# A change to a kernel

A Trainium2 kernel in raw Bass for eight cores. Each change is traced through the code before it is run; then its result is given, and at the end why.

## The inputs

The reference program's inputs, by name, type and shape, before any split over the cores:

~~~text
L0_attn_hidden_states: float32 [1, 8192, 2048]
L0_attn_Wq: float32 [2048, 2048]
L0_attn_Wk: float32 [2048, 2048]
L0_attn_Wv: float32 [2048, 2048]
L0_attn_Wo: float32 [2048, 2048]
L0_attn_bo: float32 [2048]
L0_ffn_w1: float32 [5632, 2048]
L0_ffn_w2: float32 [5632, 2048]
L0_ffn_w3: float32 [2048, 5632]
~~~

## The kernel

This version passes the check below. Parts that the changes do not touch are left out, as marked.

~~~python
import numpy as np
import ml_dtypes
from collections import namedtuple
import concourse.bass as bass
import concourse.mybir as mybir
from concourse.bass_utils import run_bass_kernel_spmd
F32 = mybir.dt.float32
BF16 = mybir.dt.bfloat16
I16 = mybir.dt.int16
AF = mybir.ActivationFunctionType
ALU = mybir.AluOpType
AX = mybir.AxisListType
BF16NP = ml_dtypes.bfloat16
NCORES = 8
T = 1024
S = 8192
D = 2048
FF = 5632
NFC = 44
NDC = 16
NPAIR = 15
NABS = 50
NBLK = 14
CSH = 20.0
NEG = -1.0e9
EPS_LN = 1.0e-5
EPS_Q = 1.0e-8
SWAP = [i ^ 16 for i in range(32)]
Step = namedtuple("Step", "n p qc kt o masked run i last")
Group = namedtuple("Group", "kind p part index")
def plan():
    steps, runs, base = [], [], []
    def add_run(p, qc, kts):
        r = len(runs)
        for i, kt in enumerate(kts):
            d = kt - (qc * 4 if p == 15 else 4 + qc * 4)
            diag = 0 <= d < 4 and not (p == 15 and kt >= 8)
            steps.append(Step(len(steps), p, qc, kt, d * 128 if diag else 0, diag,
                              r, i, i == len(kts) - 1))
        runs.append((p, qc, len(steps) // 2 - 1))
# ... lines 41 to 68 left out
    before, rest = groups[:nbefore], groups[nbefore:]
    points = [(0.0, 0.0), (4.0, 3.2)] + [(base[p] + 2.2, 10.0 * p + 6.0) for p in range(1, 14)]
    points.append((base[14] + 6.0, float(len(rest))))
    def made(b):
        for (b0, g0), (b1, g1) in zip(points, points[1:]):
            if b <= b1:
                return g0 + (g1 - g0) * (b - b0) / (b1 - b0)
        return float(len(rest))
# ... lines 77 to 83 left out
    def turn(kind, x, *blocks):
        for h, b in enumerate(blocks):
            turns.setdefault(b, []).append((kind, x, h))
# ... lines 87 to 89 left out
    for p in range(NPAIR):
        at = []
# ... lines 92 to 99 left out
                turn("g", x, *b)
        elif p < 13:
            t = 4 * p + 4
            if p == 1:
                at += [(3, "stat", t), (4, "stat", t + 1), (9, "stat", t + 2),
                       (11, "stat", t + 3), (12, "norm", t), (14, "norm", t + 1),
                       (17, "norm", t + 2), (19, "norm", t + 3)]
                b = base[1] + 15
            else:
                at += [(4, "stat", t + 2), (6, "stat", t + 3), (7, "stat", t),
                       (8, "stat", t + 1), (11, "norm", t), (13, "norm", t + 1),
                       (14, "norm", t + 2), (16, "norm", t + 3)]
                b = base[p] + 12
            for k in range(4):
                turn("g", t + k, b + 2 * k, b + 2 * k + 1)
        sums = {0: (), 1: ((6, 4), (10, 4), (13, 4)), 6: (), 7: (),
                9: ((1, 4), (3, 4), (5, 4), (10, 4)),
                13: [(i, k % 2) for k, i in enumerate((4, 5, 6, 7, 8, 10, 11, 12))],
                14: [(i, k % 2) for k, i in enumerate((1, 3, 5, 7))]}
        for p1 in (10, 11, 12):
            sums[p1] = ((14, 0), (17, 1))
        for i, k in sums.get(p, ((1, 4), (3, 4), (5, 4), (10, 4), (12, 4))):
            at.append((i, "abs", na))
            room[na] = k
            na += 1
        at.sort(key=lambda u: u[0])
        for i, kind, x in at:
            back.setdefault(base[p] + i, []).append((kind, x))
    assert na == NABS
    return steps, runs, base, before, rest, share, done, back, room, turns
STEPS, RUNS, BASE, BEFORE, REST, SHARE, DONE, BACK, ROOM, TURN = plan()
NBLOCK = len(STEPS) // 2
NITER = NBLOCK + 5
PLACE = {}
NEXT = {}
# ... lines 135 to 140 left out
AFAR = [u for n in range(BASE[8], NITER) for u in BACK.get(n, []) if u[0] == "abs"][0]
GROUPS = BEFORE + REST
DONEAT = {g[:3]: b for b, gs in DONE.items() for g in gs}
ABSAT = {x: b for b, us in BACK.items() for kind, x in us if kind == "abs"}
TURNAT = {u: (b, i) for b, us in TURN.items() for i, u in enumerate(us)}
FIND = {g[:3]: g for g in GROUPS}
MIDDLE = [min(lo + 8, hi) for lo, hi in SHARE]
for (kind, x, h), (b, i) in TURNAT.items():
    assert i < 2 and (kind == "l" or x < 4 or b > DONEAT["vg", x // 4 - 1, 0])
LASTG = {qc: r for r, (p, qc, e) in enumerate(RUNS) if p == 15}
FIRSTG = {qc: r for r, (p, qc, e) in reversed(list(enumerate(RUNS))) if p == 15}
def late():
    at = {}
# ... lines 154 to 165 left out
LATE = late()
WORDER = [x for b in sorted(LATE) for kind, x in LATE[b] if kind == "wo"]
PORDER = [x for x in WORDER if x != 14] + [14]
class Engine:
    def __init__(self):
        self.last = None
class Count:
    def __init__(self, sem, name, table, engine=None):
        self.sem, self.name, self.table, self.engine = sem, name, table, engine
        self.n = 0
    def up(self, step=None, by=1):
        self.n += by
        if step is not None:
            self.table[self.name, step] = self.n
        if self.engine is not None:
            self.engine.last = (self.sem, self.n)
        return self.sem, by
    def at(self, step):
        if "complete" in self.table:
            return self.sem, self.table[self.name, step]
        return self.sem, 1
def build_nc(table):
    nc = bass.Bass(target_bir_lowering=False, dynamic_dma_scratch_size=4096)
    d_xhal = nc.dram_tensor("x_hal", [1536, D], F32, kind="ExternalInput")
    d_xg = nc.dram_tensor("x_glob", [S, D], F32, kind="ExternalInput")
    d_wq = nc.dram_tensor("wq_t", [16, 128, D], F32, kind="ExternalInput")
    d_wk = nc.dram_tensor("wk_t", [16, 128, D], F32, kind="ExternalInput")
    d_wv = nc.dram_tensor("wv_t", [16, 128, D], F32, kind="ExternalInput")
    d_wo = nc.dram_tensor("wo_t", [16, 128, D], F32, kind="ExternalInput")
    d_bo = nc.dram_tensor("bo_bc", [128, D], F32, kind="ExternalInput")
    d_w1 = nc.dram_tensor("w1_t", [NFC, 128, D], F32, kind="ExternalInput")
    d_w2 = nc.dram_tensor("w2_t", [NFC, 128, D], F32, kind="ExternalInput")
    d_w3 = nc.dram_tensor("w3_t", [NFC, 128, D], F32, kind="ExternalInput")
    d_cl = nc.dram_tensor("cos_loc", [128, 1536], BF16, kind="ExternalInput")
    d_sl = nc.dram_tensor("sin_loc", [128, 1536], BF16, kind="ExternalInput")
    d_cg = nc.dram_tensor("cos_glob", [128, S], BF16, kind="ExternalInput")
    d_sg = nc.dram_tensor("sin_glob", [128, S], BF16, kind="ExternalInput")
    d_msk = nc.dram_tensor("triangle", [128, 256], BF16, kind="ExternalInput")
    d_bl = nc.dram_tensor("bias_loc", [128, 24], F32, kind="ExternalInput")
    d_bg = nc.dram_tensor("bias_glob", [128, 128], F32, kind="ExternalInput")
    d_id = nc.dram_tensor("identb", [128, 128], BF16, kind="ExternalInput")
    d_y = nc.dram_tensor("y", [T, D], F32, kind="ExternalOutput")
    d_r1 = nc.dram_tensor("r1", [T, D], F32, kind="Internal")
    from contextlib import ExitStack
    es = ExitStack()
    with es:
        E = es.enter_context
        AB = E(nc.sbuf_tensor("AB", [128, 45056], BF16))
        XA = E(nc.sbuf_tensor("XA", [128, 24576], BF16))
        MID = E(nc.sbuf_tensor("MID", [128, 16384], BF16))
        WQS = E(nc.sbuf_tensor("WQS", [128, 8192], BF16))
        XS = E(nc.sbuf_tensor("XS", [128, 2048], F32))
        AUX = E(nc.sbuf_tensor("AUX", [128, 7168], BF16))
        XL2 = E(nc.sbuf_tensor("XL2", [128, 2048], BF16))
        EXT = E(nc.sbuf_tensor("EXT", [128, 3072], BF16))
        BIA = E(nc.sbuf_tensor("BIA", [128, 152], F32))
        IDE = E(nc.sbuf_tensor("IDE", [128, 128], BF16))
        TRI = E(nc.sbuf_tensor("TRI", [128, 256], BF16))
        ONB = E(nc.sbuf_tensor("ONB", [128, 64], BF16))
        STT = E(nc.sbuf_tensor("STT", [128, 24], F32))
        SM = E(nc.sbuf_tensor("SM", [128, 32], F32))
        BNL = E(nc.sbuf_tensor("BNL", [128, 48], F32))
        AS = E(nc.sbuf_tensor("AS", [128, 88], F32))
        AB32 = AB.bitcast(F32)
        XA32 = XA.bitcast(F32)
        MID32 = MID.bitcast(F32)
# ... lines 232 to 236 left out
        KG = lambda kt: AB[:, 16384 + kt * 128:16384 + (kt + 1) * 128]
        KGB = lambda kt: AB[:, 16384 + kt * 128:16384 + kt * 128 + 512]
        VG = lambda kt: AB[:, 24576 + kt * 128:24576 + (kt + 1) * 128]
        GAO = lambda qc: AB32[:, 16384 + qc * 1024:16384 + qc * 1024 + 512]
        GAD = lambda qc: AB32[:, 16384 + qc * 1024 + 512:16384 + qc * 1024 + 1024]
# ... lines 242 to 245 left out
        QL = lambda p, c0, c1: MID[:, p % 2 * 1024 + c0:p % 2 * 1024 + c1]
        QGL = lambda c0, c1: EXT[:, c0:c1]
        KL = lambda p, c0, c1: MID[:, 2048 + p % 2 * 1536 + c0:2048 + p % 2 * 1536 + c1]
        VL = lambda p, kt: MID[:, 7168 + p % 2 * 1536 + kt * 128:7296 + p % 2 * 1536 + kt * 128]
        EX = lambda n: MID[:, 10240 + n % 4 * 1024:11264 + n % 4 * 1024]
        EX3 = lambda n: EX(n).rearrange("p (h q) -> p h q", h=2)
        XLT3 = lambda x: XLT[x % 2].rearrange("p (h c) -> p h c", h=2)
        XLT = [MID[:, 14336:16384], XL2[:]]
        WQ, WK, WV = WQS[:, 0:2048], WQS[:, 2048:4096], WQS[:, 4096:6144]
        WKG, WVG = WQS[:, 6144:8192], AB[:, 14336:16384]
        WQG = AB[:, 4096:6144]
        CG, SG = EXT[:, 1024:1536], EXT[:, 1536:2048]
        T1, T2 = MID[:, 6144:6656], MID[:, 6656:7168]
        REC = EXT32[:, 1024:1536]
        CL = lambda c0, c1: AUX[:, 4096 + c0:4096 + c1]
        SL = lambda c0, c1: AUX[:, 5632 + c0:5632 + c1]
        RUNBUF = [(AB32[:, 15360:15872], AB32[:, 15872:16384]),
                  (AB32[:, 10240:10752], AB32[:, 14336:14848]),
                  (MID32[:, 1792:2304], MID32[:, 4352:4864])]
        def runbuf(r):
            slot = [p for p in range(NPAIR) if BASE[p] <= RUNS[r][2]][-1]
            return RUNBUF[0 if slot < 10 else 1 if slot < 14 else 2]
        AVS = lambda r: runbuf(r)[0]
        SWP = lambda r: runbuf(r)[1]
        TRI3 = TRI[:].rearrange("p (h q) -> p h q", h=2)
        halves = lambda x: x.rearrange("p (h c) -> p h c", h=2)
        pairs2, pairs3 = AB32[:, 3072:5120], AB32[:, 5120:7168]
        keys = halves(AB32[:, 8192:16384])
        pstage = [halves(XS[:, 0:2048]), halves(AUX32[:, 0:2048]), halves(pairs2),
                  halves(pairs3)]
        def stage(u):
            k = PLACE[u]
            if u[0] == "stat":
                p = u[1] // 4 - 1
            else:
                p = [p for p in range(NPAIR) if ABSAT[u[1]] >= BASE[p]][-1]
            if k == 4:
                return halves(AB32[:, 10240:12288]) if p < 6 else keys[:, :, 1024:2048]
            if k == 2 and p >= 6:
                return keys[:, :, 0:1024]
            if k == 3 and p >= 10:
                return keys[:, :, 1024:2048]
            return pstage[k]
# ... lines 289 to 292 left out
        RG = lambda m: STT[:, 2 + m:3 + m]
        ASR = lambda m: STT[:, 5 + m:6 + m]
        GL = lambda m: STT[:, 8 + m:9 + m]
        SH = lambda tc: STT[:, 16 + tc:17 + tc]
        SX = lambda x, i: SM[:, x % 4 * 8 + i:x % 4 * 8 + i + 1]
        S4 = lambda pp, i: SM[:, pp * 16 + i:pp * 16 + i + 1]
        ONE = EXT32[:, 1024:1152]
        def wo_t(i):
            if i < 4:
                return AB[:, 36864 + i * 2048:36864 + (i + 1) * 2048]
            if i < 8:
                return XA[:, (i - 4) * 2048:(i - 3) * 2048]
            return AB[:, 16384 + (i - 8) * 2048:16384 + (i - 7) * 2048]
        BOBC = AUX32[:, 0:2048]
        APJ = lambda par: XA32[:, 4096 + par * 2048:6144 + par * 2048]
        X4 = lambda par: XA32[:, 8192 + par * 2048:10240 + par * 2048]
        XN = AB[:, 32768:34816]
# ... lines 310 to 313 left out
        WST = lambda k: XS[:, 0:2048] if k == 0 else XA32[:, (k - 1) * 2048:k * 2048]
        AW = lambda k: XA32[:, 6144 + k * 2048:8192 + k * 2048]
        QI = lambda k: (AUX[:, 4096:6144] if k == 0 else AUX[:, 0:2048]).bitcast(I16)
# ... lines 317 to 321 left out
        TMPO = AUX32[:, 3072:3584]
        BST = XA32[:, 11264:11456]
        def acc3(tc, c):
            if c < 2:
                return MID32[:, tc * 1024 + c * 512:tc * 1024 + (c + 1) * 512]
            return WQS32[:, tc * 512:(tc + 1) * 512]
        pSA = E(nc.psum_tensor("pSA", [128, 1024], F32))
        pSB = E(nc.psum_tensor("pSB", [128, 1024], F32))
        pAV = E(nc.psum_tensor("pAV", [128, 512], F32))
        pDN = E(nc.psum_tensor("pDN", [128, 512], F32))
        pG = E(nc.psum_tensor("pG", [128, 512], F32))
        pT = E(nc.psum_tensor("pT", [128, 1024], BF16))
# ... lines 334 to 341 left out
        def sem(name):
            return E(nc.semaphore(name))
        ET, EV, EA = Engine(), Engine(), Engine()
# ... lines 345 to 347 left out
        dcount = lambda name: Count(sem(name), name, table)
# ... lines 349 to 352 left out
        v_nrm, v_gam, v_tr, v_wo = (vcount("v_nrm"), vcount("v_gam"), vcount("v_tr"),
                                    vcount("v_wo"))
        v_r1, v_xn, v_q, v_hid = vcount("v_r1"), vcount("v_xn"), vcount("v_q"), vcount("v_hid")
        v_acc, v_out = vcount("v_acc"), vcount("v_out")
        a_ln, a_exp, a_val, a_den = (acount("a_ln"), acount("a_exp"), acount("a_val"),
                                     acount("a_den"))
        a_gam, a_wo, a_sig, a_out = (acount("a_gam"), acount("a_wo"), acount("a_sig"),
                                     acount("a_out"))
        a_tr = acount("a_tr")
        p_msk = dcount("p_msk")
        l_c, l_cl = dcount("l_c"), dcount("l_cl")
        l_p = [dcount("l_p%d" % k) for k in range(4)]
        l_s = [dcount("l_s%d" % k) for k in range(5)]
        l_wqkv = [dcount("l_wq"), dcount("l_wk"), dcount("l_wv")]
        l_wg = [dcount("l_wgq"), dcount("l_wgk"), dcount("l_wgv")]
        l_swp = dcount("l_swp")
        l_cg, l_bo, l_id = dcount("l_cg"), dcount("l_bo"), dcount("l_id")
        l_wo = [dcount("l_wo%d" % k) for k in range(8)]
        l_x4 = [dcount("l_x40"), dcount("l_x41")]
        l_w12 = [dcount("l_w12%d" % k) for k in range(4)]
        l_aw = [dcount("l_aw%d" % k) for k in range(3)]
        l_w3 = [dcount("l_w30"), dcount("l_w31")]
        l_r1 = [dcount("l_r10"), dcount("l_r11")]
        s_r1 = [dcount("s_r10"), dcount("s_r11")]
        s_o = [dcount("s_o0"), dcount("s_o1")]
        block = E(nc.Block())
        def kt0(g):
            return (g.p + 2) * 4
        def normed(tt):
            return (a_ln if tt < 8 and tt % 2 else v_ln).at(("xlt", "l", tt))
        def left(r):
            return v_nrm.at(r if RUNS[r][0] == 15 else ("left", r))
        def chains(b):
            return [(r, p, qc) for r, p, qc in ended(b) if p < 15 or r == LASTG[qc]]
        def ended(b):
            return [(r, p, qc) for r, (p, qc, e) in enumerate(RUNS) if e + 2 == b]
        def wbuf(n):
            return 0 if n < 4 else n % 4
        def wprev(n):
            if n in (5, 6, 7):
                return None
            return n - 1 if n < 5 else n - 4
# ... lines 395 to 400 left out
        def up_bank(g):
            return banks[up_at[g] % 8]
        def beside(n):
            if n < 4:
                return []
            if n < NFC:
                k = n - 4
                left = 2 * NFC - NABS
                lo, hi = [min(left, (left * x + 34) // 35) for x in (k, k + 1)]
                return [(1, NABS - NFC + j) for j in range(lo, hi)]
            k = n - NFC
            lo, hi = [min(NFC, (44 * x + 38) // 39) for x in (k, k + 1)]
            return [(2, j) for j in range(lo, hi)]
# ... lines 414 to 431 left out
        def _(t):
# ... lines 433 to 492 left out
            def values(*block):
                for s in block:
                    n, p, kt = s.n, s.p, s.kt
                    if s.i == 0 and s.run:
                        t.wait_ge(*left(s.run - 1))
                        if RUNS[s.run - 1][0] < 15:
                            t.wait_ge(*a_den.at(("left", s.run - 1)))
                    if kt % 4 == 0 or s.i == 0:
                        if p < 15:
                            t.wait_ge(*a_val.at(FIND["v", p, kt // 4]))
                        else:
                            t.wait_ge(*a_val.at(FIND["vg", kt // 4 - 2, 0]))
                    t.wait_ge(*(p_msk.at(n) if s.masked else a_exp.at(n)))
                    w = VG(kt) if p == 15 else VL(p, kt)
                    for h in range(2):
                        t.matmul(pAV[h * 64:h * 64 + 64, s.o:512], w[:, h * 64:h * 64 + 64],
                                 EX(n)[:, h * 512 + s.o:h * 512 + 512],
                                 start=(s.i == 0), stop=s.last, tile_position=(0, h * 64))
                for s in block:
                    for h in range(2):
                        c = h * 64 + s.i % 2 * 32
                        if s.i == 1 and s.o:
                            t.matmul(pDN[c:c + 32, :], ONB[:, 32:64],
                                     EX(s.n - 1)[:, h * 512:h * 512 + 512],
                                     start=True, stop=False, tile_position=(0, c))
                        i = t.matmul(pDN[c:c + 32, s.o:512], ONB[:, 0:32],
                                     EX(s.n)[:, h * 512 + s.o:h * 512 + 512],
                                     start=(s.i == 0 or s.i == 1 and s.o == 0),
                                     stop=block[1].last, tile_position=(0, c))
                i.then_inc(*t_av.up(s.n // 2))
            def turned(b, i):
                u = TURN[b][i]
                x, h = u[1], u[2]
                t.wait_ge(*v_ln.at(("xlt",) + u[:2]))
                t.wait_ge(*a_exp.at(2 * b + i))
                for k in range(8):
                    m = t.transpose(pS16[i][:, k * 128:(k + 1) * 128],
                                    XLT[x % 2][:, (h * 8 + k) * 128:(h * 8 + k + 1) * 128],
                                    IDE[:])
                m.then_inc(*t_tr.up(u))
            def turn_whole(tt):
                t.wait_ge(*normed(tt))
                if tt >= 2:
                    t.wait_ge(*a_tr.at(("l", tt - 2)))
                for k in range(16):
                    i = t.transpose(pS16[tt % 2][:, k * 128:(k + 1) * 128],
                                    XLT[tt % 2][:, k * 128:(k + 1) * 128], IDE[:])
                i.then_inc(*t_tr.up(("l", tt)))
# ... lines 541 to 566 left out
            def transposes2(tc):
                for rnd, dst in ((0, pG16), (1, pT)):
                    t.wait_ge(*v_xn.at(tc))
                    if tc:
                        t.wait_ge(*v_tr.at(("f", tc - 1, rnd)))
                    for k in range(8):
                        i = t.transpose(dst[:, k * 128:(k + 1) * 128],
                                        XN[:, (rnd * 8 + k) * 128:(rnd * 8 + k + 1) * 128],
                                        IDE[:])
                    i.then_inc(*t_tr.up(("f", tc, rnd)))
            def wo_product(g, pc):
                tc, hs = divmod(g, 4)
                return t.matmul(banks[g % 6], attn_fm(pc)[:, tc * 128:(tc + 1) * 128],
                                wo_t(pc)[:, hs * 512:(hs + 1) * 512],
                                start=(pc == PORDER[0]), stop=(pc == PORDER[15]))
            t.wait_ge(*left(len(RUNS) - 1))
            t.wait_ge(*a_den.at(("left", len(RUNS) - 1)))
            for i, pc in enumerate(PORDER):
                if i == 0 or WORDER.index(pc) // 2 != WORDER.index(PORDER[i - 1]) // 2:
                    t.wait_ge(*l_wo[WORDER.index(pc) // 2].at("all"))
                if pc == 14:
                    t.wait_ge(*v_nrm.at(len(RUNS) - 1))
                for g in range(6):
                    m = wo_product(g, pc)
                    if i == 15:
                        m.then_inc(*t_wo.up(g))
            t.wait_ge(*v_gam.at(("sum", 0)))
            t.matmul(pG[:, 0:1], ONE, ASR(0), start=True, stop=True).then_inc(*t_gam.up(0))
            for g in range(6, 32):
                t.wait_ge(*v_wo.at(("add", g - 6)))
                for pc in PORDER:
                    m = wo_product(g, pc)
# ... lines 599 to 603 left out
            def consumed(i):
                n, th = up_order[i]
                if n == "gamma":
                    return a_gam.at(th)
                return a_sig.at((n, th)) if n < NFC else v_hid.at((n, th))
            t.wait_ge(*v_tr.at(("f", 3, 1)))
            for i, (n, th) in enumerate(up_order):
                if i < 6:
                    t.wait_ge(*v_wo.at(("add", 26 + (i + 4) % 6)))
                if i == 2:
                    transposes2(6)
# ... lines 615 to 620 left out
                if n == "gamma":
                    t.wait_ge(*v_gam.at(("sum", th)))
                    t.matmul(banks[i % 8][:, 0:1], ONE, ASR(th), start=True,
                             stop=True).then_inc(*t_gam.up(th))
                    continue
                t.wait_ge(*v_q.at(n))
# ... lines 627 to 663 left out
        def _(v):
            def stat(src, key):
                x = key[1]
                for c in range(4):
                    i = v.bn_stats(bnl(x % 2)[:, c * 6:(c + 1) * 6],
                                   src[:, c // 2, c % 2 * 512:c % 2 * 512 + 512])
                i.then_inc(*v_ln.up())
                v.wait_ge(*EV.last)
                v.bn_aggr(SM[:, x % 4 * 8:x % 4 * 8 + 2], bnl(x % 2)).then_inc(
                    *v_ln.up(("var",) + key))
                if key[0] == "l" and x < 8 and x % 2:
                    v.wait_ge(*EV.last)
                    v.tensor_scalar(SX(x, 4), SX(x, 0), -1.0, None,
                                    ALU.mult).then_inc(*v_ln.up(("mean",) + key))
            def norm(src, key):
                x = key[1]
                v.wait_ge(*a_ln.at(("rstd",) + key))
                v.tensor_scalar(XLT3(x), src, SX(x, 0), SX(x, 3), ALU.subtract,
                                ALU.mult).then_inc(*v_ln.up(("xlt",) + key))
            def rope(g):
# ... lines 684 to 700 left out
                src = pF[g.index % 2]
                v.wait_ge(*EV.last)
                v.tensor_tensor(T2, src, sin, ALU.mult).then_inc(*v_rope.up())
                v.tensor_tensor(T1, src, cos, ALU.mult).then_inc(*v_rope.up(("raw", g)))
                v.wait_ge(*EV.last)
                v.stream_shuffle(T2, T2, SWAP).then_inc(*v_rope.up())
                v.wait_ge(*EV.last)
                v.tensor_tensor(dst, T1, T2, ALU.add).then_inc(
                    *v_rope.up(("out", g.kind, g.p, g.part)))
            def absum(src, col, ready, key, axes=AX.X):
                v.wait_ge(*ready)
                v.tensor_reduce(AS[:, col:col + 1], src, axes, ALU.add,
                                apply_absolute_value=True).then_inc(*v_abs.up(key))
            def abs_total(m):
                c0 = 44 if m == 1 else 0
                v.wait_ge(*EV.last)
                v.tensor_reduce(ASR(m), AS[:, c0:c0 + 44], AX.X,
                                ALU.add).then_inc(*v_gam.up(("sum", m)))
            def leave(r, p, qc):
                v.wait_ge(*t_av.at(RUNS[r][2]))
                if p < 15:
                    v.wait_ge(*EV.last)
                    v.tensor_copy(AVS(r), pAV[:]).then_inc(*v_nrm.up(("left", r)))
                    return
                if r == FIRSTG[qc]:
                    v.tensor_copy(GAO(qc), pAV[:]).then_inc(*v_nrm.up())
                    v.tensor_copy(GAD(qc), pDN[:]).then_inc(*v_nrm.up(r))
                else:
                    v.wait_ge(*EV.last)
                    v.tensor_tensor(GAO(qc), GAO(qc), pAV[:], ALU.add).then_inc(*v_nrm.up())
                    v.tensor_tensor(GAD(qc), GAD(qc), pDN[:], ALU.add).then_inc(*v_nrm.up(r))
            v.memset(ONB[:, 0:32], 1.0).then_inc(*v_gam.up())
            v.memset(ONB[:, 32:64], 0.0).then_inc(*v_gam.up())
            v.memset(EPSC, EPS_LN).then_inc(*v_gam.up())
            v.memset(EPS8, EPS_Q).then_inc(*v_gam.up("ones"))
            def local_stat(tt):
                v.wait_ge(*l_p[tt % 4].at(tt))
                stat(pstage[tt % 4], ("l", tt))
            def local_norm(tt):
                if tt == 11:
                    v.wait_ge(*t_tr.at(("l", 9, 1)))
                elif tt >= 2:
                    v.wait_ge(*t_tr.at(("l", tt - 2)))
                norm(pstage[tt % 4], ("l", tt))
            for tt in range(12):
                if tt >= 4 and tt < 12 and (tt - 4) % 2 and tt - 4 < 8:
# ... lines 747 to 759 left out
            for b in range(NITER):
# ... lines 761 to 765 left out
                for kind, x in BACK.get(b, []):
                    if kind == "abs":
                        absum(stage((kind, x)), x, l_s[PLACE[kind, x]].at((kind, x)), x, AX.XY)
                    elif kind == "lnorm":
                        local_norm(x)
                    elif kind == "stat":
                        v.wait_ge(*l_s[PLACE[kind, x]].at((kind, x)))
                        stat(stage((kind, x)), ("g", x))
                    else:
                        v.wait_ge(*t_tr.at(("g", x - 2, 1) if x >= 2 else ("l", x + 10, 1)))
                        norm(stage(("stat", x)), ("g", x))
                for r, p, qc in chains(b - 2):
                    v.wait_ge(*a_den.at(r))
                    v.tensor_tensor(attn(p, qc), AVS(r) if p < 15 else GAO(qc), REC,
                                    ALU.mult).then_inc(*v_nrm.up(r if p < 15 else ("g", qc)))
                for r, p, qc in chains(b - 1):
                    v.wait_ge(*l_swp.at(r))
                    v.wait_ge(*EV.last)
                    v.tensor_tensor(REC, REC if p < 15 else GAD(qc), SWP(r),
                                    ALU.add).then_inc(*v_nrm.up(("sum", r)))
            v.wait_ge(*EV.last)
            v.memset(ONE, 1.0).then_inc(*v_gam.up())
            abs_total(0)
            def quantise(src, m, tmp, dst, key, free):
                v.wait_ge(*EV.last)
                v.tensor_scalar(tmp, src, RG(m), -1.0, ALU.mult,
                                ALU.max).then_inc(*v_q.up(("staged", key)))
                if free is not None:
                    v.wait_ge(*free)
                v.wait_ge(*EV.last)
                v.tensor_scalar(dst, tmp, 1.0, None, ALU.min).then_inc(*v_q.up(key))
            def quant12(n):
                v.wait_ge(*l_w12[wbuf(n)].at(n))
                if n in (0, NFC):
                    v.wait_ge(*a_gam.at(n // NFC))
                quantise(WST(wbuf(n)), n // NFC, QI(n % 2 if n >= 4 else 0), w12q(n), n,
                         t_up.at((n - 4, 1)) if n >= 4 else None)
            def add_bias(tc, hs):
                g = tc * 4 + hs
                pp = tc % 2
                v.wait_ge(*t_wo.at(g))
                v.wait_ge(*EV.last)
                v.scalar_tensor_tensor(
                    APJ(pp)[:, hs * 512:(hs + 1) * 512], banks[g % 6], 1.0,
                    BOBC[:, hs * 512:(hs + 1) * 512], ALU.mult, ALU.add,
                    accum_out=S4(pp, hs)).then_inc(*v_wo.up(("add", g)))
            def ap_mean(tc):
                pp = tc % 2
                v.wait_ge(*EV.last)
                v.tensor_reduce(S4(pp, 4), SM[:, pp * 16:pp * 16 + 4], AX.X,
                                ALU.add).then_inc(*v_wo.up())
                v.wait_ge(*EV.last)
                v.tensor_scalar(S4(pp, 5), S4(pp, 4), -1.0 / D, None,
                                ALU.mult).then_inc(*v_wo.up(("mean", tc)))
            def r1_tile(tc):
                pp = tc % 2
                v.wait_ge(*a_wo.at(("rstd", tc)))
                v.wait_ge(*EV.last)
                v.wait_ge(*l_x4[pp].at(tc))
                v.scalar_tensor_tensor(X4(pp), APJ(pp), S4(pp, 8), X4(pp),
                                       ALU.mult, ALU.add,
                                       accum_out=S4(pp, 10)).then_inc(*v_r1.up(tc))
                v.tensor_scalar(SH(tc), S4(pp, 5), S4(pp, 8), None,
                                ALU.mult).then_inc(*v_r1.up())
                v.wait_ge(*EV.last)
                v.tensor_scalar(S4(pp, 11), S4(pp, 10), -1.0 / D, None,
                                ALU.mult).then_inc(*v_r1.up(("mean", tc)))
            def xn_tile(tc):
                pp = tc % 2
                v.wait_ge(*a_wo.at(("rstd2", tc)))
                v.wait_ge(*EV.last)
                if tc:
                    v.wait_ge(*t_tr.at(("f", tc - 1, 1)))
                v.tensor_scalar(XN, X4(pp), S4(pp, 11), S4(pp, 14), ALU.add,
                                ALU.mult).then_inc(*v_xn.up(tc))
            def xln2_tile(tc):
                for rnd, src in ((0, pG16), (1, pT)):
                    v.wait_ge(*t_tr.at(("f", tc, rnd)))
                    v.wait_ge(*EV.last)
                    v.tensor_copy(mid3[:, rnd * 8:(rnd + 1) * 8, tc * 128:(tc + 1) * 128],
                                  src[:]).then_inc(*v_tr.up(("f", tc, rnd)))
# ... lines 847 to 869 left out
            def hidden(n, th):
                h = hid(n - NFC)[:, th * 512:(th + 1) * 512]
                v.wait_ge(*t_up.at((n, th)))
                v.wait_ge(*a_sig.at((n - NFC, th)))
                v.tensor_tensor(h, up_bank((n, th)), h, ALU.mult).then_inc(*v_hid.up((n, th)))
# ... lines 875 to 916 left out
            for c in range(3):
# ... lines 918 to 920 left out
                for tc in range(0, 8, 2):
                    v.wait_ge(*t_dn.at((c, 7 if c == 2 else tc)))
                    v.wait_ge(*EV.last)
                    v.tensor_copy(acc3(tc, c), banks[tc][:]).then_inc(*v_acc.up((c, tc)))
                while done < (place[c + 1, 3] + 1 if c < 2 else len(units)):
                    quant3(done)
                    done += 1
                for tc in range(8):
                    if tc % 2:
                        v.wait_ge(*a_out.at(("acc", c, tc)))
                    else:
                        v.wait_ge(*EV.last)
                    v.bn_stats(BST[:, tc * 24 + c * 6:tc * 24 + (c + 1) * 6],
                               acc3(tc, c)).then_inc(*v_out.up())
            for tc in range(8):
                pp = tc % 2
                v.wait_ge(*t_dn.at((3, tc)))
                v.wait_ge(*EV.last)
                v.bn_stats(BST[:, tc * 24 + 18:tc * 24 + 24],
                           banks[tc][:]).then_inc(*v_out.up())
                v.wait_ge(*EV.last)
                v.bn_aggr(SM[:, pp * 16:pp * 16 + 2],
                          BST[:, tc * 24:(tc + 1) * 24]).then_inc(*v_out.up(("var", tc)))
                v.wait_ge(*a_out.at(tc))
                v.wait_ge(*EV.last)
                v.scalar_tensor_tensor(S4(pp, 4), S4(pp, 0), S4(pp, 3), SH(tc), ALU.mult,
                                       ALU.subtract).then_inc(*v_out.up())
                v.wait_ge(*EV.last)
                for c in range(4):
                    src = acc3(tc, c) if c < 3 else banks[tc][:]
# ... lines 951 to 954 left out
                for c in range(4):
                    v.wait_ge(*EV.last)
                    o = W3S(pp)[:, c * 512:(c + 1) * 512]
                    v.tensor_tensor(o, o, acc3(tc, c) if c < 3 else TMPO,
                                    ALU.add).then_inc(*v_out.up(("out", tc, c)))
        @block.scalar
        def _(a):
            def rstd(key):
                x = key[1]
                a.wait_ge(*v_ln.at(("var",) + key))
                a.activation(SX(x, 2), SX(x, 1), AF.Ln, bias=EPSC).then_inc(*a_ln.up())
                a.wait_ge(*EA.last)
                a.activation(SX(x, 3), SX(x, 2), AF.Exp,
                             scale=-0.5).then_inc(*a_ln.up(("rstd",) + key))
            def value(g):
                a.wait_ge(*t_prj.at(g))
                if len(g.kind) == 2:
                    if g.p == 10:
                        a.wait_ge(*v_nrm.at([r for r in range(len(RUNS))
                                             if RUNS[r][0] < 10][-1]))
                    dst = AB[:, 24576 + kt0(g) * 128:24576 + kt0(g) * 128 + 512]
                else:
                    if g.p >= 2:
                        a.wait_ge(*t_av.at([e for p, qc, e in RUNS
                                            if p == g.p - 2 and qc == 1][0]))
                    c0 = 7168 + g.p % 2 * 1536 + g.part * 512
                    dst = MID[:, c0:c0 + 512]
                a.activation(dst, pF[g.index % 2], AF.Copy).then_inc(*a_val.up(g))
            def inverse(r):
                a.wait_ge(*EA.last)
                a.activation(REC, REC, AF.Ln).then_inc(*a_den.up())
                a.wait_ge(*EA.last)
                a.activation(REC, REC, AF.Exp, scale=-1.0).then_inc(*a_den.up(r))
            a.wait_ge(*v_gam.at("ones"))
            def turn_local(tt):
                a.wait_ge(*t_tr.at(("l", tt)))
                a.activation(xa3[:, :, tt * 128:(tt + 1) * 128],
                             pS16[tt % 2].rearrange("p (d t) -> p d t", d=16),
                             AF.Copy).then_inc(*a_tr.up(("l", tt)))
            def turn_half(b, i):
                u = TURN[b][i]
                kind, x, h = u
                if kind == "g" and x >= 4 and x % 4 == 0 and h == 0:
                    a.wait_ge(*t_prj.at(FIND["vg", x // 4 - 1, 0]))
                a.wait_ge(*t_tr.at(u))
                x3, c0 = (xg3, x % 4 * 128) if kind == "g" else (xa3, x * 128)
                a.activation(x3[:, h * 8:(h + 1) * 8, c0:c0 + 128],
                             pS16[i][:, 0:1024].rearrange("p (d t) -> p d t", d=8),
                             AF.Copy).then_inc(*a_tr.up(u))
            for tt in range(12):
                rstd(("l", tt))
                if tt < 8 and tt % 2:
                    a.wait_ge(*v_ln.at(("mean", "l", tt)))
                    a.wait_ge(*EA.last)
                    a.activation(SX(tt, 5), SX(tt, 4), AF.Identity,
                                 scale=SX(tt, 3)).then_inc(*a_ln.up())
                    if tt >= 2:
                        a.wait_ge(*t_tr.at(("l", tt - 2)))
                    a.wait_ge(*EA.last)
                    a.activation(XLT3(tt), pstage[tt % 4], AF.Identity, bias=SX(tt, 5),
                                 scale=SX(tt, 3)).then_inc(*a_ln.up(("xlt", "l", tt)))
# ... lines 1016 to 1019 left out
                if tt == 6:
                    value(BEFORE[0])
            used = None
            a.wait_ge(*l_c.at("all"))
            for b in range(NITER):
                for r, p, qc in ended(b):
                    if p < 15:
                        a.wait_ge(*t_av.at(RUNS[r][2]))
                        if used is not None:
                            a.wait_ge(*v_nrm.at(used))
                        a.activation(REC, pDN[:], AF.Copy).then_inc(*a_den.up(("left", r)))
                if b < NBLOCK:
                    for s in STEPS[2 * b:2 * b + 2]:
                        n = s.n
                        a.wait_ge(*t_sc.at(n))
                        if b >= 2 and n % 2 == 0:
                            a.wait_ge(*t_av.at(b - 2))
                        a.activation(EX3(n)[:, :, s.o:512], pS3[n % 2][:, :, s.o:512], AF.Exp,
                                     bias=(bg_c if s.p == 15 else bl_c)(s.qc, s.kt),
                                     scale=0.125).then_inc(*a_exp.up(n))
                for r, p, qc in chains(b - 2):
                    a.wait_ge(*v_nrm.at(("sum", r)))
                    inverse(r)
                    used = r if p < 15 else ("g", qc)
                if b == 0:
                    value(BEFORE[4])
                early = [g for g in DONE.get(b, [])
                         if 16 * (REST.index(g) + 1) <= MIDDLE[b] and g.kind[0] == "v"]
                for g in early:
                    value(g)
                if b in TURN:
# ... lines 1051 to 1059 left out
            def gamma(m, src):
                a.wait_ge(*t_gam.at(m))
                a.wait_ge(*EA.last)
                a.activation(GL(m), src, AF.Ln, scale=1.0 / (float(FF) * D),
                             bias=EPS8).then_inc(*a_gam.up())
                a.wait_ge(*EA.last)
                a.activation(RG(m), GL(m), AF.Exp, scale=-1.0).then_inc(*a_gam.up(m))
            gamma(0, pG[:, 0:1])
            for tc in range(8):
                pp = tc % 2
                a.wait_ge(*v_wo.at(("mean", tc)))
                a.wait_ge(*EA.last)
                a.activation(JUNK4, APJ(pp), AF.Square, bias=S4(pp, 5),
                             accum_out=S4(pp, 6)).then_inc(*a_wo.up())
                a.wait_ge(*EA.last)
                a.activation(S4(pp, 7), S4(pp, 6), AF.Ln, bias=EPSC,
                             scale=1.0 / D).then_inc(*a_wo.up())
                a.wait_ge(*EA.last)
                a.activation(S4(pp, 8), S4(pp, 7), AF.Exp,
                             scale=-0.5).then_inc(*a_wo.up(("rstd", tc)))
                a.wait_ge(*v_r1.at(("mean", tc)))
                a.wait_ge(*EA.last)
                a.activation(JUNK4, X4(pp), AF.Square, bias=S4(pp, 11),
                             accum_out=S4(pp, 12)).then_inc(*a_wo.up())
                a.wait_ge(*EA.last)
                a.activation(S4(pp, 13), S4(pp, 12), AF.Ln, bias=EPSC,
                             scale=1.0 / D).then_inc(*a_wo.up())
                a.wait_ge(*EA.last)
                a.activation(S4(pp, 14), S4(pp, 13), AF.Exp,
                             scale=-0.5).then_inc(*a_wo.up(("rstd2", tc)))
# ... lines 1090 to 1101 left out
            for c in range(3):
                for tc in range(1, 8, 2):
                    a.wait_ge(*t_dn.at((c, 7 if c == 2 else tc)))
                    a.wait_ge(*EA.last)
                    a.activation(acc3(tc, c), banks[tc][:],
                                 AF.Copy).then_inc(*a_out.up(("acc", c, tc)))
            for tc in range(8):
                pp = tc % 2
                a.wait_ge(*v_out.at(("var", tc)))
                a.wait_ge(*EA.last)
                a.activation(S4(pp, 2), S4(pp, 1), AF.Ln,
                             bias=EPSC).then_inc(*a_out.up())
                a.wait_ge(*EA.last)
                a.activation(S4(pp, 3), S4(pp, 2), AF.Exp,
                             scale=-0.5).then_inc(*a_out.up(tc))
        @block.gpsimd
        def _(g):
            srcs = (d_wq, d_wk, d_wv)
            def pair_weight(k, p):
                g.dma_start((WQ, WK, WV)[k], srcs[k].ap()[p, :, :]).then_inc(
                    *l_wqkv[k].up(p, 16))
# ... lines 1123 to 1132 left out
            def mask(s):
                x = EX3(s.n)[:, :, s.o:s.o + 128]
                g.wait_ge(*a_exp.at(s.n))
                g.tensor_tensor(x, x, TRI3, ALU.mult).then_inc(*p_msk.up(s.n))
            for b in range(NITER):
# ... lines 1138 to 1141 left out
                for kind, x in LATE.get(b, []):
# ... lines 1143 to 1148 left out
                    elif kind == "wo":
# ... lines 1150 to 1158 left out
                        if x in (10, 14):
                            g.wait_ge(*v_nrm.at([r for r in range(len(RUNS))
                                                 if RUNS[r][0] < 14][-1]))
                        g.dma_start(wo_t(x), d_wo.ap()[x, :, :]).then_inc(
# ... lines 1163 to 1167 left out
        def _(y):
            def pload(tt):
                y.dma_start(pstage[tt % 4], halves(d_xhal.ap()[tt * 128:(tt + 1) * 128, :])
                            ).then_inc(*l_p[tt % 4].up(tt, 16))
            def sload(u):
                if u is None:
                    return
                kind, x = u
                if kind == "stat":
                    src = d_xg.ap()[1024 + x * 128:1152 + x * 128, :]
                else:
                    src = (d_w1 if x < NFC else d_w2).ap()[x % NFC, :, :]
                y.dma_start(stage(u), halves(src)).then_inc(*l_s[PLACE[u]].up(u, 16))
# ... lines 1181 to 1187 left out
            for dst, src in ((CL(0, 1536), d_cl.ap()), (SL(0, 1536), d_sl.ap())):
                y.dma_start(dst, src).then_inc(*l_cl.up("all", 16))
            for tt in range(10):
                y.wait_ge(*normed(tt))
                if tt < 8:
                    pload(tt + 4)
                else:
                    sload(("stat", tt - 8))
            sload(("abs", 0))
            summed_run = None
            for b in range(NITER):
                if b == BASE[8] - 2:
                    sload(AFAR)
                for r, p, qc in chains(b):
                    y.wait_ge(*(a_den.at(("left", r)) if p < 15 else v_nrm.at(r)))
                    if summed_run is not None:
                        y.wait_ge(*v_nrm.at(("sum", summed_run)))
                    summed_run = r
                    den = REC if p < 15 else GAD(qc)
                    for k in range(4):
                        h = k ^ 1
                        y.dma_start(SWP(r)[k * 32:k * 32 + 32, :],
                                    den[h * 32:h * 32 + 32, :]).then_inc(*l_swp.up(r, 16))
                for kind, x in BACK.get(b, []):
                    if kind == "lnorm":
                        y.wait_ge(*normed(x))
                        sload(("stat", x - 8))
                    elif kind == "norm":
                        y.wait_ge(*v_ln.at(("xlt", "g", x)))
                        sload(NEXT.get(("stat", x)))
                    elif kind == "abs":
                        y.wait_ge(*v_abs.at(x))
                        if NEXT.get(("abs", x)) != AFAR:
                            sload(NEXT.get(("abs", x)))
            y.wait_ge(*v_abs.at(NABS - 1))
            y.dma_start(BOBC, d_bo.ap()).then_inc(*l_bo.up("all", 16))
            y.wait_ge(*t_prj.at(REST[-1]))
# ... lines 1225 to 1227 left out
            def wload12(n):
                if n and wprev(n) is not None:
                    y.wait_ge(*v_q.at(("staged", wprev(n))))
                y.dma_start(WST(wbuf(n)), (d_w2 if n >= NFC else d_w1).ap()[n % NFC, :, :]
                            ).then_inc(*l_w12[wbuf(n)].up(n, 16))
            def aload(a):
                m, j = summed[a]
                if a >= 3:
                    y.wait_ge(*v_abs.at(("up",) + summed[a - 3]))
                y.dma_start(AW(a % 3), (d_w3 if m == 2 else d_w2).ap()[j, :, :]).then_inc(
                    *l_aw[a % 3].up(a, 16))
# ... lines 1239 to 1260 left out
            def wload3(i):
                c, u = units[i]
                if i >= 2:
                    y.wait_ge(*v_q.at(("staged", ("w3",) + units[i - 2])))
                elif i == 0:
                    y.wait_ge(*v_q.at(("staged", 84)))
                else:
                    y.wait_ge(*v_q.at(87))
                y.dma_start(
                    W3S(i % 2).rearrange("p (j c) -> p j c", j=4),
                    d_w3.ap()[u * 4:(u + 1) * 4, :, c * 512:(c + 1) * 512].rearrange(
                        "j p c -> p j c")).then_inc(*l_w3[i % 2].up((c, u), 16))
# ... lines 1273 to 1296 left out
ORDER = np.concatenate([np.arange(0, 16), np.arange(32, 48),
                        np.arange(16, 32), np.arange(48, 64)])
def _rope_tables(pos):
    inv = 1.0 / (10000.0 ** (np.arange(0, 64, 2, dtype=np.float64) / 64.0))
    ang = pos[None, :].astype(np.float64) * inv[:, None]
    ang64 = np.concatenate([ang, ang], 0)[ORDER]
    c = np.cos(ang64)
    s = np.sin(ang64) * np.where(ORDER < 32, 1.0, -1.0)[:, None]
    c = np.concatenate([c, c], 0).astype(np.float32)
    s = np.concatenate([s, s], 0).astype(np.float32)
    return c.astype(BF16NP), s.astype(BF16NP)
# ... lines 1308 to 1319 left out
    def qkv_tiles(W):
        t = W.reshape(16, 128, 16, 128).transpose(0, 3, 2, 1)
        return np.ascontiguousarray(t).reshape(16, 128, 2048)
# ... lines 1323 to 1328 left out
    def ffn_tiles(w):
        t = w.reshape(44, 128, 16, 128).transpose(0, 3, 2, 1)
        return np.ascontiguousarray(t).reshape(44, 128, 2048)
# ... lines 1332 to 1356 left out
        for qc in range(2):
# ... lines 1358 to 1381 left out
~~~

## The check

Each version is built for the chip and then run in the instruction-level simulator with its race detector on. The run must end, and the outputs must be finite and agree with the reference within bounds. A version can fail by a data race, a semaphore race, a deadlock, NaN or inf, wrong values, a read of memory that it has not written, or a refusal by the build. The simulator fills memory that was never written with NaN and refuses most reads of bytes that still belong to an earlier tile. The race detector takes semaphore waits and drains, with what follows from them, as order. Queue order serves between TensorE's matmuls and transposes, except in the row-tile case below; on another engine it does not order a compute instruction's write after an earlier compute instruction's read, whatever the distance. It also counts as data races, when nothing orders them, two engines on one PSUM bank and 32-partition quadrant, reads included; two matmuls from different row tiles of one tiling mode into one bank and quadrant; and two Pool instructions in which different Q7 cores both read or both write the same 16 partitions, the cores being counted from each operand's start partition. A wait on an engine's compute instruction covers its earlier compute instructions. Most reads of SBUF or PSUM bytes last written under another tensor's name are refused, padding included.

## Change 1, to the kernel above

~~~diff
--- before.py
+++ after.py
@@ -259,14 +259,11 @@
         REC = EXT32[:, 1024:1536]
         CL = lambda c0, c1: AUX[:, 4096 + c0:4096 + c1]
         SL = lambda c0, c1: AUX[:, 5632 + c0:5632 + c1]
-        RUNBUF = [(AB32[:, 15360:15872], AB32[:, 15872:16384]),
-                  (AB32[:, 10240:10752], AB32[:, 14336:14848]),
-                  (MID32[:, 1792:2304], MID32[:, 4352:4864])]
+        RUNBUF = [AB32[:, 15360:15872], AB32[:, 10240:10752], MID32[:, 1792:2304]]
         def runbuf(r):
             slot = [p for p in range(NPAIR) if BASE[p] <= RUNS[r][2]][-1]
             return RUNBUF[0 if slot < 10 else 1 if slot < 14 else 2]
-        AVS = lambda r: runbuf(r)[0]
-        SWP = lambda r: runbuf(r)[1]
+        AVS = lambda r: runbuf(r)
         TRI3 = TRI[:].rearrange("p (h q) -> p h q", h=2)
         halves = lambda x: x.rearrange("p (h c) -> p h c", h=2)
         pairs2, pairs3 = AB32[:, 3072:5120], AB32[:, 5120:7168]
@@ -365,7 +362,6 @@
         l_s = [dcount("l_s%d" % k) for k in range(5)]
         l_wqkv = [dcount("l_wq"), dcount("l_wk"), dcount("l_wv")]
         l_wg = [dcount("l_wgq"), dcount("l_wgk"), dcount("l_wgv")]
-        l_swp = dcount("l_swp")
         l_cg, l_bo, l_id = dcount("l_cg"), dcount("l_bo"), dcount("l_id")
         l_wo = [dcount("l_wo%d" % k) for k in range(8)]
         l_x4 = [dcount("l_x40"), dcount("l_x41")]
@@ -508,17 +504,10 @@
                         t.matmul(pAV[h * 64:h * 64 + 64, s.o:512], w[:, h * 64:h * 64 + 64],
                                  EX(n)[:, h * 512 + s.o:h * 512 + 512],
                                  start=(s.i == 0), stop=s.last, tile_position=(0, h * 64))
-                for s in block:
                     for h in range(2):
-                        c = h * 64 + s.i % 2 * 32
-                        if s.i == 1 and s.o:
-                            t.matmul(pDN[c:c + 32, :], ONB[:, 32:64],
-                                     EX(s.n - 1)[:, h * 512:h * 512 + 512],
-                                     start=True, stop=False, tile_position=(0, c))
-                        i = t.matmul(pDN[c:c + 32, s.o:512], ONB[:, 0:32],
-                                     EX(s.n)[:, h * 512 + s.o:h * 512 + 512],
-                                     start=(s.i == 0 or s.i == 1 and s.o == 0),
-                                     stop=block[1].last, tile_position=(0, c))
+                        i = t.matmul(pDN[h * 64:h * 64 + 64, s.o:512], ONB[:, 0:64],
+                                     EX(n)[:, h * 512 + s.o:h * 512 + 512],
+                                     start=(s.i == 0), stop=s.last, tile_position=(0, h * 64))
                 i.then_inc(*t_av.up(s.n // 2))
             def turned(b, i):
                 u = TURN[b][i]
@@ -729,8 +718,7 @@
                     v.wait_ge(*EV.last)
                     v.tensor_tensor(GAO(qc), GAO(qc), pAV[:], ALU.add).then_inc(*v_nrm.up())
                     v.tensor_tensor(GAD(qc), GAD(qc), pDN[:], ALU.add).then_inc(*v_nrm.up(r))
-            v.memset(ONB[:, 0:32], 1.0).then_inc(*v_gam.up())
-            v.memset(ONB[:, 32:64], 0.0).then_inc(*v_gam.up())
+            v.memset(ONB[:], 1.0).then_inc(*v_gam.up())
             v.memset(EPSC, EPS_LN).then_inc(*v_gam.up())
             v.memset(EPS8, EPS_Q).then_inc(*v_gam.up("ones"))
             def local_stat(tt):
@@ -778,11 +766,6 @@
                     v.wait_ge(*a_den.at(r))
                     v.tensor_tensor(attn(p, qc), AVS(r) if p < 15 else GAO(qc), REC,
                                     ALU.mult).then_inc(*v_nrm.up(r if p < 15 else ("g", qc)))
-                for r, p, qc in chains(b - 1):
-                    v.wait_ge(*l_swp.at(r))
-                    v.wait_ge(*EV.last)
-                    v.tensor_tensor(REC, REC if p < 15 else GAD(qc), SWP(r),
-                                    ALU.add).then_inc(*v_nrm.up(("sum", r)))
             v.wait_ge(*EV.last)
             v.memset(ONE, 1.0).then_inc(*v_gam.up())
             abs_total(0)
@@ -982,8 +965,6 @@
                 a.activation(dst, pF[g.index % 2], AF.Copy).then_inc(*a_val.up(g))
             def inverse(r):
                 a.wait_ge(*EA.last)
-                a.activation(REC, REC, AF.Ln).then_inc(*a_den.up())
-                a.wait_ge(*EA.last)
                 a.activation(REC, REC, AF.Exp, scale=-1.0).then_inc(*a_den.up(r))
             a.wait_ge(*v_gam.at("ones"))
             def turn_local(tt):
@@ -1027,7 +1008,7 @@
                         a.wait_ge(*t_av.at(RUNS[r][2]))
                         if used is not None:
                             a.wait_ge(*v_nrm.at(used))
-                        a.activation(REC, pDN[:], AF.Copy).then_inc(*a_den.up(("left", r)))
+                        a.activation(REC, pDN[:], AF.Ln).then_inc(*a_den.up(("left", r)))
                 if b < NBLOCK:
                     for s in STEPS[2 * b:2 * b + 2]:
                         n = s.n
@@ -1037,8 +1018,11 @@
                         a.activation(EX3(n)[:, :, s.o:512], pS3[n % 2][:, :, s.o:512], AF.Exp,
                                      bias=(bg_c if s.p == 15 else bl_c)(s.qc, s.kt),
                                      scale=0.125).then_inc(*a_exp.up(n))
-                for r, p, qc in chains(b - 2):
-                    a.wait_ge(*v_nrm.at(("sum", r)))
+                for r, p, qc in chains(b - 1):
+                    if p == 15:
+                        a.wait_ge(*v_nrm.at(r))
+                        a.wait_ge(*v_nrm.at(used))
+                        a.activation(REC, GAD(qc), AF.Ln).then_inc(*a_den.up())
                     inverse(r)
                     used = r if p < 15 else ("g", qc)
                 if b == 0:
@@ -1194,20 +1178,9 @@
                 else:
                     sload(("stat", tt - 8))
             sload(("abs", 0))
-            summed_run = None
             for b in range(NITER):
                 if b == BASE[8] - 2:
                     sload(AFAR)
-                for r, p, qc in chains(b):
-                    y.wait_ge(*(a_den.at(("left", r)) if p < 15 else v_nrm.at(r)))
-                    if summed_run is not None:
-                        y.wait_ge(*v_nrm.at(("sum", summed_run)))
-                    summed_run = r
-                    den = REC if p < 15 else GAD(qc)
-                    for k in range(4):
-                        h = k ^ 1
-                        y.dma_start(SWP(r)[k * 32:k * 32 + 32, :],
-                                    den[h * 32:h * 32 + 32, :]).then_inc(*l_swp.up(r, 16))
                 for kind, x in BACK.get(b, []):
                     if kind == "lnorm":
                         y.wait_ge(*normed(x))
~~~

### Trace

1. Hunks in order.
 - `RUNBUF` loses its second buffer, `SWP` goes, and `AVS(r)` becomes `runbuf(r)`.
 - The `l_swp` semaphore goes.
 - `values`: the pDN matmuls move into the first loop, with 64 output partitions, `ONB[:, 0:64]` as weights and `start=(s.i == 0)`.
 - `ONB` becomes all ones, in one memset.
 - VectorE loses the `chains(b - 1)` block, with its waits on `l_swp` and `EV.last` and its `("sum", r)` count.
 - `inverse` keeps only the Exp.
 - The leave activation becomes Ln from pDN.
 - ScalarE's chain step moves from `chains(b - 2)` to `chains(b - 1)`, with a Ln of GAD for p == 15.
 - The sync queue loses the swap DMAs.

2. pDN arithmetic. Old quadrants `h*64 + s.i%2*32` held even and odd partial sums, which the swap added. Now each head writes its sum to all 64 of its partitions. Does step 1 with `s.o` > 0 leave columns unwritten? `start` falls on `s.i == 0`, and later steps add only to `s.o:512`. pAV uses the identical flags and columns, so its group has the same coverage. The head-0 start clears quadrants 0-1 and the head-1 start clears quadrants 2-3 of the bank, so neither erases the other. The Trainium skill's PSUM page gives that zero region. The stationary operand is [128, 64] at tile (0, h*64), matching the output partitions, and both heads use row tile 0. Values are right.

3. Increment and masks. `i` is the last pDN matmul of the second step, so `t_av` covers the whole block. Each `EX(n)` read follows `p_msk` or `a_exp` for that n. The old read of `EX(s.n - 1)` is gone. EX reuse still waits `t_av.at(b - 2)`.

4. ONB. `ONB[:]` is written before `v_gam` "ones". ScalarE waits for that before any work, and the value matmuls wait on `a_exp`. Covered.

5. pDN reuse. For p < 15 the next run's first matmul waits `a_den.at(("left", r))`, which the Ln still carries. For p == 15 it waits `v_nrm.at(r)`, on the GAD instruction. Nothing opens there.

6. REC through a middle local run ending at block e. ScalarE at b = e+2 waits `t_av` of e and `v_nrm.at(used)`, then writes Ln. At b = e+3 `inverse` waits `EA.last`, then Exp rewrites REC and increments `a_den(r)`. VectorE at b = e+4 waits `a_den.at(r)` and multiplies. The next Ln waits for that multiply through `used`. Write, read and overwrite of REC are ordered.

7. Global chain. At e+3 ScalarE waits `v_nrm.at(r)`, which covers the GAO and GAD updates since GAD comes second, then `v_nrm.at(used)`, then reads GAD. The multiply reads GAO after `a_den(r)`, so GAO is ordered as well. A collision needs a local run to end one block after the global one. The diagonal offset `4 + qc * 4` against the 12 local key tiles points to about eight steps, four blocks, although the `add_run` calls are left out.

8. Deadlock. For a local run VectorE's multiply at e+4 needs ScalarE's Exp at e+3, which needs only `t_av` of e and earlier work. A global Ln waits for the leave of iteration e+2 and an older multiply. No cycle appears in printed lines. The end fits too: e = NBLOCK-1 gives Ln at NBLOCK+1, Exp at NBLOCK+2 and multiply at NBLOCK+3, inside `range(NITER)` with NITER = NBLOCK+5.

9. Waits lost with the removed VectorE block. The multiply is `v.tensor_tensor(attn(p, qc), AVS(r) if p < 15 else GAO(qc), REC, ...)`, and AVS(r) was written by VectorE itself in `leave`: `v.tensor_copy(AVS(r), pAV[:]).then_inc(*v_nrm.up(("left", r)))`. What orders that copy before this read? Formerly the sum waited `EV.last`, thus the copy; ScalarE waited `("sum", r)`, and the multiply waited `a_den(r)`. That path is gone. The new leave Ln waits only for `t_av` and for `v_nrm.at(used)`, an older run. `inverse` waits only for ScalarE.

10. Does another path replace it in the middle? TensorE's values for block e+1 open the next run and wait `left(r)`, that is `v_nrm` of this copy. Their `t_av(e+1)` is awaited by ScalarE at b = e+3, before exp, through `t_av.at(b - 2)`. The chain step at e+3 comes later in ScalarE's queue, so `a_den(r)` follows the copy. Every run with e+3 < NBLOCK is ordered this way, by accident of position.

11. The last run. `pc == 14` waits `v_nrm.at(len(RUNS) - 1)` and TensorE waits `a_den.at(("left", len(RUNS) - 1))`, a key made only for p < 15, so the last run is local. Its e is NBLOCK-1, so e+3 = NBLOCK+2. The guard `if b < NBLOCK` skips exp there, and no following run waits `left(r)`. TensorE does wait `left(len(RUNS) - 1)` before the output products, but that increments nothing ScalarE awaits before its Exp. So Ln at NBLOCK+1 can follow `t_av` alone, Exp follows it, and `a_den(r)` says nothing about the AVS copy.

12. Can VectorE's own waits between close it? After `leave` in iteration NBLOCK+1 come any BACK entries, then the multiply at NBLOCK+3. Pair 14's printed sums are at 1, 3, 5 and 7 past its base. If its two local runs fill eight blocks, the last is at NBLOCK-1, before the copy. A `v.wait_ge(*EV.last)` stands after the loop, too late. Lines 761 to 765 are left out, and a wait there would be the only remaining cover. On printed lines copy and multiply are then neighbours on VectorE with no wait on the copy. The Trainium skill's VectorE page says its pipeline drain does not make a same-engine read-after-write safe and measures a stale tail in just this shape; between compute instructions queue order serves only TensorE's matmuls and transposes in the check, except in the row-tile case.

13. Remaining places. AVS overwrites follow `EV.last` in `leave`, after the earlier multiply. `memset(ONE)` overlaps REC, but it follows `EV.last` after the last multiply. With the swap DMAs gone, no DMA reads REC or GAD. No printed line still names `SWP`, `l_swp` or `("sum", r)` on `v_nrm`.

14. Weighing. Arithmetic, bank use, REC handover and termination hold on printed lines. The fault is the last local run's AVS read, whose copy lost its only semaphore path along with the sum's `EV.last`. It does not depend on timing, only on no wait hiding in lines 761 to 765. The forecast is a data race on the SBUF bytes of `AVS` between VectorE's copy and its final multiply.

Verdict before the run: it fails with a data race (chance of passing: 17 in 100).

### Result

The version failed with a data race.

~~~text
RaceCondition: Single-core race (core 0)
READ(MID) without proper synchronization with prior op WRITE(MID) which is DVE instruction #926, but this READ is only synchronized with DVE instructions through #925.
Prior Instruction I-18041 : DVE TensorCopy out=[dt.float32@MID_set+1792:[[8192, 128], [1, 512]]] in=[dt.float32@pAV_set:[[512, 128], [1, 512]]]  update:S[v_nrm]++1
Current Instruction I-18043 : DVE TensorTensor out=[dt.bfloat16@AB_set+14848:[[45056, 128], [1, 512]]] in=[dt.float32@MID_set+1792:[[8192, 128], [1, 512]], dt.float32@EXT_set+1024:[[1536, 128], [1, 512]]] op=AluOpType.mult  update:S[v_nrm]++1
~~~

## Trying a fix

Steps 9 to 12 found this fault. DVE #926 is the last local run's `AVS` copy into `MID` at 1792; the unordered READ is the final multiply, I-18043. The multiply needs its own wait: `EV.last` covers the copy and replaces the order formerly supplied through the removed sum.

~~~diff
--- before.py
+++ after.py
@@ -765,4 +765,5 @@
                 for r, p, qc in chains(b - 2):
                     v.wait_ge(*a_den.at(r))
+                    v.wait_ge(*EV.last)
                     v.tensor_tensor(attn(p, qc), AVS(r) if p < 15 else GAO(qc), REC,
                                     ALU.mult).then_inc(*v_nrm.up(r if p < 15 else ("g", qc)))
~~~

The new wait covers every earlier VectorE instruction, including copy #926, so each `AVS` or `GAO` read is ordered whatever follows the run. It waits only for work already issued on VectorE, changes no count and cannot close a cycle. The remaining risk is a second fault that this race hid, such as another order lost with the sum near the loop's end or an accuracy bound; the printed lines show none. Chance of passing: 88 in 100.

The patched version passed the check.

The run confirms that a wait on VectorE's own latest instruction, placed before the multiply, closes the race; the patched version was not run on a chip. The patch cures the fault and keeps the whole change. `EV.last` orders more than the copy, since it also covers later VectorE work, and repeats order that earlier runs already had. `v.wait_ge(*left(r))` at the same place would name the copy itself. That the pair belongs to the last run is inferred; the message names no run.

## Why change 1 failed

The deciding rule is in the stated check: semaphore waits and drains, with what follows from them, count as order, and between compute instructions queue order serves only TensorE's matmuls and transposes, except in the row-tile case. Before the change, `v.wait_ge(*EV.last)` in the `chains(b - 1)` block protected these lines.

The chip effect is unclear. The Trainium skill's VectorE page says the drain does not make a same-engine read-after-write safe, but its stale copy read only the tail of the preceding tile. This multiply reads all 512 columns from the first, and it also waits for `a_den`.

The trace in hindsight. Steps 9 to 12 decided it: the lost `EV.last`, the accidental cover of earlier runs, and the last run with no following exp wait.

Step 12 is false where it says the page "measures a stale tail in just this shape". The measured `tensor_copy` read only the tail of the tile just written, while this multiply starts at the first of 512 columns. Step 8 is false where it says the Exp at e+3 "needs only `t_av` of e and earlier work": while e+3 < NBLOCK, ScalarE's queue first waits there for `t_av` of e+1, as step 10 says.

Step 7 ("about eight steps, four blocks") and step 12's eight blocks for pair 14 rested on left-out `add_run` calls. Step 12 also left lines 761 to 765 open; the first result shows that no wait there covers this pair.

To carry over. When a block that holds a wait is deleted, list the writes that the wait covered, those of the same engine included, and find another path of waits to each later read of them. Follow the last run too, since it has no successor whose waits could cover the gap.
